# A change to a kernel

A Trainium2 kernel in raw Bass. Each change is traced through the code before it is run; then its result is given, and at the end why.

## The inputs

From the reference program:

~~~python
kernel_name = 'mk_decoder_preln_d4_seqx_r8_42da43'
~~~

The reference program's inputs, by name, type and shape:

~~~text
x: float32 [128, 64, 128]
ctx_1024: float32 [128, 64, 128]
mask_Bx1xSxS2_bf0: bool [128, 1, 64, 64]
L0_attn_Wq: float32 [128, 128]
L0_attn_Wk: float32 [128, 128]
L0_attn_Wv: float32 [128, 128]
L0_attn_Wo: float32 [128, 128]
L0_attn_bo: float32 [128]
L0_attn_Aq: float32 [16, 128]
L0_attn_Bq: float32 [128, 16]
L0_attn_Ak: float32 [16, 128]
L0_attn_Bk: float32 [128, 16]
L0_attn_Av: float32 [16, 128]
L0_attn_Bv: float32 [128, 16]
L0_attn_Ao: float32 [16, 128]
L0_attn_Bo: float32 [128, 16]
L0_xattn_w_q: float32 [128, 128]
L0_xattn_b_q: float32 [128]
L0_xattn_w_k: float32 [128, 128]
L0_xattn_b_k: float32 [128]
L0_xattn_w_v: float32 [128, 128]
L0_xattn_b_v: float32 [128]
L0_xattn_w_o: float32 [128, 128]
L0_xattn_b_o: float32 [128]
L0_ffn_gate_weight: float32 [64, 128]
L0_ffn_e_bias: float32 [64]
L0_ffn_w1: float32 [64, 64, 128]
L0_ffn_w2: float32 [64, 128, 64]
L0_ffn_w3: float32 [64, 64, 128]
L0_ffn_shared_gate: float32 [128, 128]
L0_ffn_shared_up: float32 [128, 128]
L0_ffn_shared_down: float32 [128, 128]
L1_attn_qkv_w: float32 [384, 128]
L1_attn_qkv_b: float32 [384]
L1_attn_proj_w: float32 [128, 128]
L1_attn_proj_b: float32 [128]
L1_attn_rel_pos_emb: float32 [255, 128]
L1_xattn_Wq: float32 [128, 128]
L1_xattn_bq: float32 [128]
L1_xattn_Wk: float32 [128, 128]
L1_xattn_bk: float32 [128]
L1_xattn_Wv: float32 [128, 128]
L1_xattn_bv: float32 [128]
L1_xattn_gamma: float32 [128]
L1_xattn_beta: float32 [128]
L1_ffn_w_gate: float32 [512, 128]
L1_ffn_w_up: float32 [512, 128]
L1_ffn_w_down: float32 [128, 512]
L2_attn_wq: float32 [128, 128]
L2_attn_wk: float32 [32, 128]
L2_attn_wv: float32 [32, 128]
L2_attn_wo: float32 [128, 128]
L2_xattn_wq: float32 [128, 128]
L2_xattn_wk: float32 [128, 128]
L2_xattn_wv: float32 [128, 128]
L2_xattn_wo: float32 [128, 128]
L2_xattn_bo: float32 [128]
L2_ffn_gate_w: float32 [16, 128]
L2_ffn_up_w: float32 [16, 512, 128]
L2_ffn_up_b: float32 [16, 512]
L2_ffn_gw: float32 [16, 512, 128]
L2_ffn_gb: float32 [16, 512]
L2_ffn_down_w: float32 [16, 128, 512]
L2_ffn_down_b: float32 [16, 128]
L2_ffn_sh_gate_w: float32 [256, 128]
L2_ffn_sh_up_w: float32 [256, 128]
L2_ffn_sh_down_w: float32 [128, 256]
L3_attn_Wq: float32 [128, 128]
L3_attn_bq: float32 [128]
L3_attn_Wk: float32 [8, 128]
L3_attn_Wv: float32 [8, 128]
L3_attn_bv: float32 [8]
L3_attn_Wo: float32 [128, 128]
L3_attn_bo: float32 [128]
L3_xattn_wq_w: float32 [128, 128]
L3_xattn_wq_b: float32 [128]
L3_xattn_wk_w: float32 [128, 128]
L3_xattn_wk_b: float32 [128]
L3_xattn_wv_w: float32 [128, 128]
L3_xattn_wv_b: float32 [128]
L3_xattn_wo_w: float32 [128, 128]
L3_xattn_wo_b: float32 [128]
L3_xattn_ln_g: float32 [128]
L3_xattn_ln_b: float32 [128]
L3_ffn_Wq: float32 [128, 128]
L3_ffn_Wk: float32 [128, 128]
L3_ffn_Wv: float32 [128, 128]
L3_ffn_Wo: float32 [128, 128]
L3_ffn_g1: float32 [128]
L3_ffn_b1: float32 [128]
L3_ffn_g2: float32 [128]
L3_ffn_b2: float32 [128]
L3_ffn_Wg: float32 [128, 8]
L3_ffn_W1: float32 [8, 128, 64]
L3_ffn_W2: float32 [8, 64, 128]
~~~

## The kernel

This version passes the check below. Parts that the changes do not touch are left out, as marked.

~~~python
from contextlib import ExitStack, contextmanager
import numpy as np
import concourse.bass as bass
from concourse import mybir
F32 = mybir.dt.float32
U8 = mybir.dt.uint8
U32 = mybir.dt.uint32
I32 = mybir.dt.int32
BF16 = mybir.dt.bfloat16
ALU = mybir.AluOpType
ACT = mybir.ActivationFunctionType
AX = mybir.AxisListType
P = 128
D = 128
S = 64
B = 128
T = B * S
TILES = T // P
QUADS = TILES // 4
QW = 4 * P
# ... lines 21 to 50 left out
def lasting_semaphores(k, new):
# ... lines 52 to 59 left out
    k.f_xn = new("f_xn")
    k.f_xT_psum = new("f_xT_psum")
    k.f_xT = new("f_xT")
# ... lines 63 to 85 left out
    k.b_xq_done = new("b_xq_done")
    k.b_xr_done = new("b_xr_done")
    k.b_pause_h = new("b_pause_h")
    k.b_pause_x = new("b_pause_x")
    k.f_neg = new("f_neg")
    k.f_nmr = new("f_nmr")
    k.b_scaled = new("b_scaled")
    k.b_down = new("b_down")
    k.b_hscaled = new("b_hscaled")
    k.b_res = new("b_res")
    k.b_gate = new("b_gate")
    k.b_xT = new("b_xT")
    k.b_hT = new("b_hT")
    k.bit_loaded = new("bit_loaded")
def dense_moe_semaphores(k, new):
    k.m_chain = new("m_chain")
    k.m_gate = new("m_gate")
    k.m_less = new("m_less")
    k.m_exp = new("m_exp")
    k.m_hidden = new("m_hidden")
    k.m_hT_psum = new("m_hT_psum")
    k.m_h_done = new("m_h_done")
    k.m_held = new("m_held")
    k.m_down = new("m_down")
    k.m_res = new("m_res")
    k.m_hT = new("m_hT")
def routed_semaphores(k, new):
    k.x_out_ready = [new("x_out0"), new("x_out1")]
    k.w_out_ready = [new("w_out0"), new("w_out1")]
    k.score_ready = new("score_ready")
    k.f_neg = new("f_neg")
    k.f_nmr = new("f_nmr")
    k.sig_ready = new("sig_ready")
    k.down_ready = new("down_ready")
    k.gated_ready = new("gated_ready")
    k.up_ready = new("up_ready")
    k.hidden_ready = new("hidden_ready")
    k.res_ready = new("res_ready")
    k.gate_ready = new("gate_ready")
    k.logit_ready = new("logit_ready")
    k.spill_ready = new("spill_ready")
    k.zero_ready = new("zero_ready")
    k.counts_out = new("counts_out")
    k.row64_ready = new("row64_ready")
    k.cum_ready = [new("cum0"), new("cum1")]
    k.step_done = new("step_done")
    k.cols_done = new("cols_done")
    k.shift_done = new("shift_done")
    k.ends_le = new("ends_le")
    k.row_psum = new("row_psum")
    k.row_cmp = new("row_cmp")
    k.row_tile = new("row_tile")
    k.row_sum = new("row_sum")
    k.tokenchain_ready = new("tokenchain_ready")
    k.reload_ready = new("reload_ready")
    k.pause_gather = new("pause_gather")
    k.pause_add = new("pause_add")
def small_experts_semaphores(k, new):
    k.r_chain = new("r_chain")
    k.r_group = new("r_group")
    k.r_selected = new("r_selected")
    k.r_w_raw = new("r_w_raw")
    k.r_cum = new("r_cum")
    k.r_cum_psum = new("r_cum_psum")
    k.e_y = new("e_y")
    k.e_index = new("e_index")
    k.e_xT_psum = new("e_xT_psum")
    k.e_col = new("e_col")
    k.e_scaled = new("e_scaled")
    k.e_added = new("e_added")
    k.e_sindex = new("e_sindex")
    k.e_sig = new("e_sig")
    k.e_gated = new("e_gated")
    k.e_h3 = new("e_h3")
    k.e_hid = new("e_hid")
    k.e_xT = new("e_xT")
    k.e_h1 = new("e_h1")
    k.e_w_ready = [new(f"e_w{b}") for b in range(4)]
    k.e_x_ready = [new(f"e_x{b}") for b in range(4)]
def large_experts_semaphores(k, new):
# ... lines 166 to 171 stand in the diff
    k.c_psum = new("c_psum")
    k.c_chain2 = new("c_chain2")
    k.c_total = new("c_total")
    k.g_biased = new("g_biased")
    k.g_index = new("g_index")
    k.g_xT_psum = new("g_xT_psum")
    k.g_col = new("g_col")
    k.g_scaled = new("g_scaled")
    k.g_added = [new("g_added0"), new("g_added1")]
    k.g_sindex = new("g_sindex")
    k.g_y = new("g_y")
    k.g_silu = new("g_silu")
    k.g_up = new("g_up")
    k.g_hid = new("g_hid")
    k.g_xT = new("g_xT")
    k.g_gate = new("g_gate")
    k.g_w_ready = [new("g_w0"), new("g_w1")]
    k.g_x_ready = [new("g_x0"), new("g_x1")]
class Kernel:
    pass
@contextmanager
def phase(k, *makers):
    handles = []
    k.phases += 1
    def new(name):
        handles.append(k.nc.alloc_semaphore(name=f"{name}_phase{k.phases}"))
        return handles[-1]
    for semaphores in makers:
        semaphores(k, new)
    yield
    k.nc.clear_and_free_semaphores(handles)
    k.nc.all_engine_barrier()
def tile_pipeline(eng, step, depth, count=TILES, unroll=2):
    lead = -(-depth // unroll) * unroll
    rounds = count // unroll
    for it in range(lead):
        step(it, it % unroll, count)
    with eng.Fori(lead // unroll, rounds) as group:
        for u in range(unroll):
            step(unroll * group + u, u, None)
    for it in range(unroll * rounds, count + depth - 1):
        step(it, it % unroll, count)
def ends_free(it, par):
    return it - par + 2
def active(it, back, ends):
    return ends is None or 0 <= it - back < ends
def positive(value):
    return not isinstance(value, int) or value > 0
NB = 3
CHAINS = [["L0_attn", "L0_xattn"], ["L1_attn", "L1_xattn"], ["L2_attn", "L2_xattn"], ["L3_attn", "L3_xattn", "L3_ffn"]]
def signals(name):
    names = ["mv_part", "mean_done", "mv_done", "var_done", "rstd_done", "nmr_done", "xn_done", "kT_done", "xT_done",
             "kblock_done", "first_rows", "s2_psum", "exp_done", "v_done", "o_psum", "on_done"]
    if name in CROSS:
        names += ["ctx_loaded", "loads_passed"]
    if name != "L1_xattn":
        names += ["oT_done", "y_read"]
    if name != "L3_xattn":
        names += ["low_rows", "s1_psum", "mT_done", "max_raw", "max_rest", "max_done", "inv_done"]
    if name in OUT_BIAS or name in POST_NORM:
        names += ["bias_done"]
    if name in POST_NORM:
        names += ["held_done", "post_mv_part", "post_mean_done", "post_mv_done", "post_var_done", "post_rstd_done",
                  "post_nmr_done", "post_scaled", "post_gained", "post_done"]
    if name == "L1_xattn":
        names += ["guard_pause", "v_raw", "v_high_done", "v_low_done", "guard_done", "max_guarded", "sum_done", "z_stored", "z_loaded",
                  "post_sum"]
    if name == "L3_xattn":
        names += ["mask_done"]
    if name == "L3_ffn":
        names += ["pre_mv_part", "pre_mv_done", "pre_var_done", "pre_rstd_done", "pre_held"]
    return names
PRENORM = 2
def depth_of(name):
    return {"L1_xattn": 12, "L3_xattn": 10}.get(name, 8)
def mix_back(name):
    return 6 if name == "L1_xattn" else 5
def post_back(name):
    return {"L1_xattn": 9, "L3_xattn": 7}[name]
def upto(it, back, ends, count=TILES):
# ... lines 252 to 320 left out
        for it in range(at, self.total + (depth or depth_of(self.names[-1])) - 1):
            step(it, it % NB)
def after(eng, c, signal, it, back, each=1):
# ... lines 324 to 331 left out
def moment(name, signal, it, back, later=0):
# ... lines 333 to 372 left out
        tile_pipeline(sp, step, depth_of(name), unroll=NB)
# ... lines 374 to 376 left out
def attention_pool(k, pool, c):
    nc = k.nc
    def step(it, par):
# ... lines 380 to 396 left out
        both = c.paired(it)
# ... lines 398 to 446 left out
        if norm is not None:
            name, xt = norm.name, stream_of(k, norm.name)[:, norm.columns()]
            after(pool, c, "held_done" if name == "L1_xattn" else "xn_done", it, 1)
            if name in POST_NORM:
                kept = k.held[:, norm.columns()]
# ... lines 452 to 459 left out
def stream_of(k, name):
    return k.held if name == "L3_ffn" else k.x
# ... lines 462 to 474 left out
def attention_pe(k, pe, c):
# ... lines 476 to 479 left out
    def add_rows(part, bank, keys, bk):
        if part.name == "L1_attn":
            pick, table = k.ident, (k.relposT if keys else k.relpos)[:, 512 * bk:512 * bk + 512]
# ... lines 483 to 522 left out
    def mix(part, buf, hh):
        for u in range(2):
            h = 8 * u + hh
            at = head_pos(h // GH, h % GH)
            for b in range(2):
                r = 1 - b if part.softmax and u else b
                rows = slice(S * r, S * r + S)
                mm = nc.tensor.matmul(k.ps_o[S * b:S * b + S, u, S * hh:S * hh + S],
                                      k.probT[rows, buf, at:at + S],
# ... lines 532 to 534 left out
    def step(it, par):
# ... lines 536 to 543 left out
        mm = None
# ... lines 545 to 557 left out
        if turn is not None:
            after(pe, c, "on_done", it, 6)
            mm = nc.tensor.transpose(k.ps_oT, k.o[:, b6, :], k.ident)
        if mm is not None:
            mm.then_inc(c.yv_psum, 1)
        mm = None
# ... lines 564 to 585 left out
        if norm is not None:
            after(pe, c, "xn_done", it, 1)
            mm = nc.tensor.transpose(k.ps_xT, k.xn[:, b1, :], k.ident)
# ... lines 589 to 634 left out
def attention_act(k, act, c):
    nc = k.nc
    def step(it, par):
# ... lines 638 to 642 left out
        if turn is not None:
# ... lines 644 to 647 left out
            nc.scalar.activation(k.oT[:, b6, :], k.ps_oT, ACT.Copy).then_inc(turn.did["oT_done"], 1)
        if value is not None and value.name not in VALUE_BIAS:
# ... lines 650 to 652 left out
            nc.scalar.activation(values(k, b3), heads_of(k.ps_v), ACT.Copy).then_inc(value.did["v_done"], 1)
        if norm is not None or project is not None or soft is not None:
            act.wait_ge(c.front_psum, c.fronts(it))
        if soft is not None:
            nc.scalar.activation(k.mT[:, b4, :], k.ps_mT, ACT.Copy).then_inc(soft.did["mT_done"], 1)
        if norm is not None:
# ... lines 659 to 663 left out
            else:
                if not norm.cross:
                    nc.scalar.activation(k.xnT[:, b1, P:P + S], k.ps_xT[:, 0:S], ACT.Copy)
                nc.scalar.activation(k.xnT[:, b1, 0:P], k.ps_xT, ACT.Copy).then_inc(norm.did["xT_done"], 1)
        if project is not None:
# ... lines 669 to 671 left out
            else:
                nc.scalar.activation(k.qT[:, b2, :], k.ps_q, ACT.Copy)
# ... lines 674 to 676 left out
            else:
                nc.scalar.activation(k.kT[:, b2, :], k.ps_k, ACT.Copy).then_inc(project.did["kT_done"], 1)
        if start is not None:
# ... lines 680 to 684 left out
            if start.name == "L1_xattn":
                nc.scalar.activation(k.held[:, start.columns()], k.x[:, start.columns()], ACT.Identity,
                                     scale=k.rstd[:, par, 0:1], bias=k.nmr[:, par, 0:1]).then_inc(start.did["held_done"], 1)
        if plain is not None:
            after(act, c, "o_psum", it, 5)
            nc.scalar.activation(k.o[:, b5, :].rearrange("p (u h d) -> p u h d", u=2, d=HD),
                                 mixed(k)[:, :, :, 0:HD], ACT.Copy).then_inc(plain.did["on_done"], 1)
# ... lines 692 to 697 left out
        if soft is not None:
            after(act, c, "s2_psum", it, 4)
            nc.scalar.activation(k.probT[:, b4, :], k.s2.rearrange("p c n -> p (c n)"), ACT.Exp).then_inc(
                soft.did["guard_done" if soft.name == "L1_xattn" else "exp_done"], 1)
    c.run(act, step)
def attention_dve(k, dve, c):
    nc = k.nc
    def post_sums(part, back, it, par):
        name, buf = part.name, (par - back) % NB
        post, kept = k.post[:, buf, :], k.held[:, part.columns()]
# ... lines 708 to 723 left out
    def joint_sums(start, part, back, it, par):
# ... lines 725 to 728 left out
        nc.vector.tensor_tensor(post, k.z[:, par, :], k.held[:, part.columns()], ALU.add).then_inc(part.did["post_sum"], 1)
# ... lines 730 to 753 left out
    def step(it, par):
# ... lines 755 to 762 left out
        if early is not None:
            buf = (par + PRENORM - 1) % NB
            after(dve, c, "pre_rstd_done", it, 1 - PRENORM)
            nc.vector.tensor_scalar(k.held[:, early.columns()], k.x[:, early.columns()], k.pre[:, buf, 0:1],
                                    k.pre[:, buf, 3:4], ALU.subtract, ALU.mult).then_inc(early.did["pre_held"], 1)
        both = c.paired(it)
# ... lines 769 to 781 left out
        if value is not None and value.name in VALUE_BIAS:
# ... lines 783 to 815 left out
        if guard is not None:
            after(dve, c, "guard_done", it, 5)
            nc.vector.tensor_scalar(k.probT[:, b5, :], k.probT[:, b5, :], 0.0, None,
# ... lines 819 to 850 left out
        if plain is not None:
# ... lines 852 to 857 left out
            nc.vector.tensor_tensor(k.probT[:, b4, :].rearrange("p (h s) -> p h s", h=HEADS),
# ... lines 859 to 889 left out
        self.before, self.length, self.passed = tile * length, length, 0
# ... lines 891 to 897 left out
def bitlinear_weights(k, ps):
    nc = k.nc
    with nc.Block() as block:
# ... lines 901 to 904 left out
        def _(dve):
# ... lines 906 to 911 left out
            nc.vector.tensor_copy(k.ident_bf[:, :], k.ident).then_inc(k.bw_sum, 1)
# ... lines 913 to 948 left out
def quad_moments(k, dve, m, stream, it, par):
    nc, g = k.nc, m * TILES + 4 * it
    if positive(it - 1):
        dve.wait_ge(k.f_xn, g - 4)
# ... lines 953 to 958 left out
def bitlinear_pass(k, ps, m):
# ... lines 960 to 968 left out
    with nc.Block() as block:
# ... lines 970 to 993 left out
        def _(dve):
            def step(it, par, ends):
# ... lines 996 to 1004 left out
                if active(it, 1, ends):
# ... lines 1006 to 1008 left out
                    dve.wait_ge(k.f_xn, m * TILES + 4 * t + 4)
# ... lines 1010 to 1046 left out
        def _(pe):
# ... lines 1048 to 1063 left out
            def step(it, par, ends):
# ... lines 1065 to 1084 left out
                if active(it, 1, ends):
# ... lines 1086 to 1089 left out
                    for q in range(4):
                        mm = nc.tensor.transpose(ps[:, 4, 0:QW // 2].bitcast(BF16)[:, q * P:(q + 1) * P],
# ... lines 1092 to 1095 left out
        def _(act):
            def step(it, par, ends):
# ... lines 1098 to 1113 left out
                if active(it, 3, ends):
                    t = it - 3
                    for q in range(4):
# ... lines 1117 to 1119 left out
                        nc.scalar.activation(k.b_hqT[:, q, :], ps[:, [5, 7][q % 2], 0:INNER // 2].bitcast(BF16),
                                             ACT.Copy).then_inc(k.b_hT, 1)
                if active(it, 0, ends):
# ... lines 1123 to 1125 left out
                    nc.scalar.activation(k.pause_act[:, 0:1], k.eps[:, 0:1], ACT.Copy)
                    for q in range(4):
                        nc.scalar.activation(k.b_xn[:, par, q * P:(q + 1) * P], k.x[:, bass.ds((4 * it + q) * P, P)],
                                             ACT.Identity, scale=k.q_rstd[:, par, q:q + 1],
                                             bias=k.q_nmr[:, par, q:q + 1]).then_inc(k.f_xn, 1)
                if active(it, 1, ends):
# ... lines 1132 to 1135 left out
                    nc.scalar.activation(k.b_xqT[:, b, :], ps[:, 4, 0:QW // 2].bitcast(BF16), ACT.Copy).then_inc(k.b_xT, 1)
# ... lines 1137 to 1139 left out
def dense_moe_pass(k, ps, m):
    nc = k.nc
    GL = 15
    front = k.tf(m) * TILES
    def hT_bank(q):
        return ps[:, 4 + q % 2, :]
    with nc.Block() as block:
        @block.sync
        def _(sp):
            def step(it, par, ends):
                if active(it, 2, ends):
                    t = it - 2
                    sp.wait_ge(k.m_res, t + 1)
                    sp.dma_start(k.d["out"][bass.ds(t * QW, QW), :].rearrange("(q p) c -> p q c", p=P),
                                 k.x[:, bass.ds(t * QW, QW)].rearrange("p (q c) -> p q c", q=4)).then_inc(k.stored, 16)
# ... lines 1155 to 1163 left out
        def _(dve):
# ... lines 1165 to 1207 left out
            def step(it, par, ends):
                if active(it, 0, ends):
                    quad_stats(k, dve, m, k.held, it, par)
                if active(it, 0, ends):
                    if positive(front + 4 * it - 4):
                        dve.wait_ge(k.f_xT_psum, front + 4 * it - 4)
                    quad_norm(k, dve, m, k.held, it, par, k.q_xn[:, par, :])
# ... lines 1215 to 1226 left out
                if active(it, 2, ends):
                    t = it - 2
                    xt = k.x[:, bass.ds(t * QW, QW)]
                    nc.vector.tensor_tensor(xt, xt, k.held[:, bass.ds(t * QW, QW)], ALU.add).then_inc(k.m_held, 1)
# ... lines 1231 to 1235 left out
        def _(pe):
            def transposes(t, q):
# ... lines 1238 to 1240 left out
                for c in range(4):
                    mm = nc.tensor.transpose(hT_bank(q)[:, c * P:(c + 1) * P], k.m_h[q][:, c * P:(c + 1) * P], k.ident)
# ... lines 1243 to 1251 left out
            def step(it, par, ends):
                if active(it, 1, ends):
                    t, b = it - 1, 1 - par
                    pe.wait_ge(k.f_xT, front + 4 * t + 4)
                    for q in range(4):
                        mm = nc.tensor.matmul(ps[:, 7, ME * q:ME * (q + 1)], k.q_xnT[:, b, q * P:(q + 1) * P],
                                              k.moe_gate[:, :], start=True, stop=True)
                    mm.then_inc(k.m_gate, 1)
                    for q in range(4):
                        if positive(4 * t + q - 3):
                            pe.wait_ge(k.m_h_done, 4 * t + q - 3)
                        nc.tensor.matmul(ps[:, q, :], k.q_xnT[:, b, q * P:(q + 1) * P], k.moe_w1[:, :], start=True,
                                         stop=True).then_inc(k.m_hidden, 1)
                if active(it, 0, ends):
                    pe.wait_ge(k.f_xn, m * TILES + 4 * it + 4)
                    if positive(front + 4 * it):
                        pe.wait_ge(k.f_xT, front + 4 * it)
                    if positive(GL * (it - 1) + 1):
                        pe.wait_ge(k.m_chain, GL * (it - 1) + 1)
                    for q in range(4):
                        mm = nc.tensor.transpose(ps[:, 7, q * P:(q + 1) * P], k.q_xn[:, par, q * P:(q + 1) * P], k.ident)
                    mm.then_inc(k.f_xT_psum, 4)
# ... lines 1274 to 1282 left out
        def _(act):
            def step(it, par, ends):
# ... lines 1285 to 1288 left out
                if active(it, 0, ends):
                    act.wait_ge(k.f_xT_psum, front + 4 * it + 4)
                    if positive(4 * (it - 1)):
                        act.wait_ge(k.m_hidden, 4 * (it - 1))
                    nc.scalar.activation(k.q_xnT[:, par, :], ps[:, 7, :], ACT.Identity, scale=k.norm_cols[:, 2:3],
                                         bias=k.norm_cols[:, 3:4]).then_inc(k.f_xT, 4)
                if active(it, 2, ends):
                    t = it - 2
                    for q in range(4):
# ... lines 1298 to 1300 left out
                        nc.scalar.activation(k.m_hTs[q], hT_bank(q), ACT.Copy).then_inc(k.m_hT, 1)
            tile_pipeline(act, step, 3, count=QUADS)
class Routed:
    def __init__(self, name, experts, blocks, shared, scratch):
        self.name = name
        self.E = experts
# ... lines 1307 to 1311 left out
def quad_stats(k, dve, m, stream, it, par):
    nc, g = k.nc, m * TILES + 4 * it
    if positive(g - 4):
        dve.wait_ge(k.f_xn, g - 4)
# ... lines 1316 to 1324 left out
def quad_pool(k, pool, m, it, par):
    nc, g = k.nc, m * TILES + 4 * it
    pool.wait_ge(k.f_var, g + 4)
    if positive(g - 4):
        pool.wait_ge(k.f_xn, g - 4)
    nc.gpsimd.tensor_tensor(k.q_rstd[:, par, :], k.q_vareps[:, par, :], k.half_power[:, 0:1].broadcast_to([P, 4]),
                            ALU.pow).then_inc(k.f_rstd, 4)
def quad_norm(k, dve, m, stream, it, par, out):
    nc, g = k.nc, m * TILES + 4 * it
    dve.wait_ge(k.f_rstd, g + 4)
    for q in range(4):
        nc.vector.tensor_scalar(out[:, q * P:(q + 1) * P], stream[:, bass.ds((4 * it + q) * P, P)],
                                k.q_meanvar[:, par, q, 0:1], k.q_rstd[:, par, q:q + 1], ALU.subtract,
                                ALU.mult).then_inc(k.f_xn, 1)
def route_pass(k, ps, m, r):
    nc = k.nc
    E = r.E
    CL = 56
    GL = 1
    front = k.tf(m) * TILES
# ... lines 1345 to 1347 left out
    with nc.Block() as block:
        @block.gpsimd
        def _(pool):
# ... lines 1351 to 1366 left out
            def groups(t, b):
                pool.wait_ge(k.score_ready, t + 1)
                if positive(t - 1):
                    pool.wait_ge(k.r_chain, CL * (t - 1))
                nc.gpsimd.tensor_tensor(by_tile(k.r_sfc2[:, b, :]), by_tile(k.r_score[:, b, :]),
                                        k.e_bias[:, :].rearrange("p (o e) -> p o e", o=1).broadcast_to([P, 4, E]),
                                        ALU.add).then_inc(k.r_group, 1)
            def weigh(t, b):
                pool.wait_ge(k.r_selected, t + 1)
                if positive(8 * (t - b)):
                    pool.wait_ge(k.w_out_ready[b], 8 * (t - b))
                nc.gpsimd.tensor_tensor(k.r_w[:, b, :], k.r_score[:, b, :], k.r_sel[:, b, :],
# ... lines 1379 to 1388 left out
        def _(sp):
            def step(it, par, ends):
                if active(it, 1, ends):
                    t, b = it - 1, 1 - par
                    rows = r.table[bass.ds(4 * t * P, 4 * P), :].rearrange("(q p) c -> p q c", p=P)
                    sp.wait_ge(k.f_xn, m * TILES + 4 * t + 4)
                    sp.dma_start(rows[:, :, 0:D], k.q_xn[:, b, :].rearrange("p (q c) -> p q c", q=4)
                                 ).then_inc(k.x_out_ready[b], 16)
                if active(it, 2, ends):
# ... lines 1398 to 1400 left out
                    sp.dma_start(rows[:, :, D:D + E], k.r_w[:, b, 0:4 * E].rearrange("p (q e) -> p q e", q=4)
                                 ).then_inc(k.w_out_ready[b], 16)
                if active(it, 3, ends):
                    sp.wait_ge(k.res_ready, it - 2)
                    sp.dma_start(k.x_dram[bass.ds((it - 3) * QW, QW), :].rearrange("(q p) c -> p q c", p=P),
                                 k.x[:, bass.ds((it - 3) * QW, QW)].rearrange("p (q c) -> p q c", q=4)
# ... lines 1407 to 1409 left out
            for b in range(2):
                sp.wait_ge(k.x_out_ready[b], 8 * QUADS)
                sp.wait_ge(k.w_out_ready[b], 8 * QUADS)
        @block.vector
        def _(dve):
            nc.vector.memset(k.r_carry[:, :], 0.0).then_inc(k.r_cum, 1)
            def stats(it, par):
                g = m * TILES + 4 * it
                if positive(it - 1):
                    dve.wait_ge(k.f_xn, g - 4)
# ... lines 1420 to 1430 left out
            def residual(t):
                dve.wait_ge(k.down_ready, t + 1)
                xt = k.x[:, bass.ds(t * QW, QW)]
                nc.vector.tensor_tensor(xt, xt, ps[:, 6, :], ALU.add).then_inc(k.res_ready, 1)
            def route(t, b):
# ... lines 1436 to 1473 left out
                for q in range(4):
                    nc.vector.max(k.r_top[:, 8 * q:8 * q + 8], sfc[:, E * q:E * (q + 1)]).then_inc(k.r_chain, 1)
# ... lines 1476 to 1478 left out
                for q in range(4):
                    nc.vector.match_replace(left[:, E * q:E * (q + 1)], k.r_top[:, 8 * q:8 * q + 8],
                                            sfc[:, E * q:E * (q + 1)], LOWEST).then_inc(k.r_chain, 1)
# ... lines 1482 to 1494 left out
                nc.vector.scalar_tensor_tensor(by_tile(w), by_tile(w), ROUTE_SCALE,
                                               k.r_sum[:, 4:8].rearrange("p (q o) -> p q o", o=1).broadcast_to([P, 4, E]),
# ... lines 1497 to 1507 left out
        def _(pe):
            def step(it, par, ends):
                if active(it, 1, ends):
                    t, b = it - 1, 1 - par
                    xT = k.q_xnT[:, b, :]
                    pe.wait_ge(k.f_xT, front + 4 * t + 4)
                    if positive(t):
                        pe.wait_ge(k.score_ready, t)
                    for q in range(4):
                        mm = nc.tensor.matmul(ps[:, 4, E * q:E * (q + 1)], xT[:, q * P:(q + 1) * P], k.router[r.name][:, :],
                                              start=True, stop=True)
                    mm.then_inc(k.logit_ready, 1)
                if active(it, 3, ends):
                    t, b = it - 3, 1 - par
                    pe.wait_ge(k.r_selected, t + 1)
                    pe.wait_ge(k.r_cum, 2 * t + 1)
                    for q in range(4):
                        mm = nc.tensor.matmul(ps[0:E, 5, q * P:QW], k.r_sel[:, b, E * q:E * (q + 1)],
                                              k.consts[:, C_UPPER:C_UPPER + QW - q * P], start=q == 0, stop=q == 3,
                                              skip_group_check=True)
                    mm.then_inc(k.r_cum_psum, 1)
                if active(it, 0, ends):
                    pe.wait_ge(k.f_xn, m * TILES + 4 * it + 4)
                    if positive(front + 4 * it):
                        pe.wait_ge(k.f_xT, front + 4 * it)
                    for q in range(4):
                        mm = nc.tensor.transpose(ps[:, 7, q * P:(q + 1) * P], k.q_xn[:, par, q * P:(q + 1) * P], k.ident)
                    mm.then_inc(k.f_xT_psum, 4)
                if active(it, 2, ends):
                    t, b = it - 2, par
                    pe.wait_ge(k.hidden_ready, t + 1)
                    if positive(t):
                        pe.wait_ge(k.res_ready, t)
                    for q in range(4):
                        mm = nc.tensor.matmul(ps[:, 6, q * P:(q + 1) * P], hidden[:, b, q * P:(q + 1) * P],
                                              k.sh_down[r.name][:, 0, :], start=True, stop=True)
                    mm.then_inc(k.down_ready, 1)
                if active(it, 1, ends):
                    t = it - 1
                    if positive(t):
                        pe.wait_ge(k.sig_ready, t)
                    nc.tensor.matmul(ps[:, 0, :], k.sh_gate[r.name][:, 0:P], xT, start=True, stop=True).then_inc(k.gate_ready, 1)
                    if positive(t):
                        pe.wait_ge(k.hidden_ready, t)
                    nc.tensor.matmul(ps[:, 2, :], k.sh_up[r.name][:, 0:P], xT, start=True, stop=True).then_inc(k.up_ready, 1)
            tile_pipeline(pe, step, 4, count=QUADS)
        @block.scalar
        def _(act):
            def step(it, par, ends):
                if active(it, 0, ends):
                    act.wait_ge(k.f_nmr, it + 1)
                    if positive(8 * (it - par)):
                        act.wait_ge(k.x_out_ready[par], 8 * (it - par))
                    if positive(front + 4 * it - 4):
                        act.wait_ge(k.f_xT_psum, front + 4 * it - 4)
                    nc.scalar.activation(k.pause_act[:, 0:1], k.eps[:, 0:1], ACT.Copy)
                    for q in range(4):
                        nc.scalar.activation(k.q_xn[:, par, q * P:(q + 1) * P], k.x[:, bass.ds((4 * it + q) * P, P)],
                                             ACT.Identity, scale=k.q_rstd[:, par, q:q + 1],
                                             bias=k.q_nmr[:, par, q:q + 1]).then_inc(k.f_xn, 1)
                if active(it, 1, ends):
                    t, b = it - 1, 1 - par
                    act.wait_ge(k.logit_ready, t + 1)
                    if positive(t - 1):
                        act.wait_ge(k.r_w_raw, t - 1)
                    nc.scalar.activation(k.r_score[:, b, 0:4 * E], ps[:, 4, 0:4 * E], ACT.Sigmoid).then_inc(k.score_ready, 1)
                if active(it, 3, ends):
                    t = it - 3
                    act.wait_ge(k.r_cum_psum, t + 1)
                    act.wait_ge(k.r_cum, 2 * t + 1)
                    nc.scalar.activation(k.held[0:E, bass.ds(t * QW, QW)], ps[0:E, 5, :], ACT.Identity,
                                         bias=k.r_carry[0:E, 0:1]).then_inc(k.r_cum, 1)
                    act.wait_ge(k.r_cum, 2 * t + 2)
                    nc.scalar.activation(k.r_carry[0:E, 0:1], ps[0:E, 5, QW - 1:QW], ACT.Identity,
                                         bias=k.r_carry[0:E, 0:1]).then_inc(k.r_cum, 1)
                if active(it, 0, ends):
                    act.wait_ge(k.f_xT_psum, front + 4 * it + 4)
                    if positive(it - 1):
                        act.wait_ge(k.up_ready, it - 1)
                    nc.scalar.activation(k.q_xnT[:, par, :], ps[:, 7, :], ACT.Copy).then_inc(k.f_xT, 4)
                if active(it, 1, ends):
                    t, b = it - 1, 1 - par
                    act.wait_ge(k.gate_ready, t + 1)
                    if positive(t - 1):
                        act.wait_ge(k.down_ready, t - 1)
                    nc.scalar.activation(hidden[:, b, :], ps[:, 0, :], ACT.Silu).then_inc(k.sig_ready, 1)
            tile_pipeline(act, step, 4, count=QUADS)
def score_pass(k, ps, m, r):
    nc = k.nc
    E = r.E
    front = k.tf(m) * TILES
    scoreT = k.prob[0:E, :, QW:2 * QW]
    with nc.Block() as block:
        @block.gpsimd
        def _(pool):
            def step(it, par, ends):
                if active(it, 0, ends):
                    quad_scale(k, pool, m, it, par)
            tile_pipeline(pool, step, 3, count=QUADS)
        @block.sync
        def _(sp):
            def step(it, par, ends):
                if active(it, 1, ends):
                    t, b = it - 1, 1 - par
                    rows = r.table[bass.ds(4 * t * P, 4 * P), :].rearrange("(q p) c -> p q c", p=P)
# ... lines 1613 to 1623 stand in the diff
            tile_pipeline(sp, step, 3, count=QUADS)
            for b in range(2):
                sp.wait_ge(k.x_out_ready[b], 8 * QUADS)
                sp.wait_ge(k.w_out_ready[b], 8 * QUADS)
                sp.wait_ge(k.s_out_ready[b], 8 * QUADS)
# ... lines 1629 to 1681 stand in the diff
                        act.wait_ge(k.x_out_ready[par], 8 * (it - par))
                    if positive(it - 1):
                        act.wait_ge(k.f_xT_psum, front + 4 * it - 4)
                    nc.scalar.activation(k.pause_act[:, 0:1], k.eps[:, 0:1], ACT.Copy)
                    for q in range(4):
# ... lines 1687 to 1695 stand in the diff
    W = T // 8
    FC = r.FC
    CC = 7
    cap = float(r.NB * P)
    score, work, work2, cum = k.prob[:, 0, :], k.prob[:, 1, :], k.probT[:, 0, :], k.probT[:, 1, :]
    chunk, earlier = k.consts[:, C_CHUNK:C_CHUNK + P], k.consts[:, C_EARLIER:C_EARLIER + P]
    hidden = [h[:, 0:FC * QW].rearrange("p (c n) -> p c n", c=FC) for h in (k.relpos, k.relposT)]
    with nc.Block() as block:
        @block.sync
        def _(sp):
            sp.dma_start(score, k.score_dram.rearrange("e (c n) -> (e c) n", c=8)).then_inc(k.c_io, 16)
            def step(it, par, ends):
                if active(it, 2, ends):
                    t = it - 2
                    sp.wait_ge(k.res_ready, t + 1)
                    sp.dma_start(k.x_dram[bass.ds(t * QW, QW), :].rearrange("(q p) c -> p q c", p=P),
                                 k.x[:, bass.ds(t * QW, QW)].rearrange("p (q c) -> p q c", q=4)
                                 ).then_inc(k.spill_ready, 16)
            tile_pipeline(sp, step, 3, count=QUADS)
            sp.wait_ge(k.c_io, 16)
            sp.wait_ge(k.spill_ready, 16 * QUADS)
        @block.gpsimd
        def _(pool):
            nc.gpsimd.memset(k.c_thr[:, 0, :], 0.0).then_inc(k.c_zero, 1)
        @block.vector
        def _(dve):
            dve.wait_ge(k.c_zero, 1)
            dve.wait_ge(k.c_io, 16)
            thr, cand, reached, best = k.c_thr[:, 0, :], k.c_cand[:, :], k.c_reached[:, :], k.c_best[:, :]
            def step(it, par, ends):
                if active(it, 0, ends):
                    count = Count(it, CC)
                    nc.vector.tensor_tensor(cand.bitcast(I32), thr.bitcast(I32).broadcast_to([P, 3]),
                                            k.bits[:, bass.ds(3 * it, 3)], ALU.bitwise_or).then_inc(k.c_chain, 1)
                    dve.wait_ge(k.c_chain, count.next())
                    for j in range(3):
                        nc.vector.tensor_scalar(k.c_work[:, j, :], score, cand[:, j:j + 1], None, ALU.is_ge, ALU.add,
                                                accum_out=k.c_count[:, j:j + 1]).then_inc(k.c_chain, 1)
                        counted = count.next()
                    dve.wait_ge(k.c_chain, counted)
                if active(it, 1, ends):
                    t, b = it - 1, 1 - par
                    dve.wait_ge(k.sig_ready, t + 1)
                    dve.wait_ge(k.up_ready, t + 1)
                    nc.vector.tensor_tensor(hidden[b], hidden[b], ps[:, 3:3 + FC, :], ALU.mult).then_inc(k.hidden_ready, 1)
                if active(it, 2, ends):
                    t = it - 2
                    dve.wait_ge(k.down_ready, t + 1)
                    xt = k.x[:, bass.ds(t * QW, QW)]
                    nc.vector.tensor_tensor(xt, xt, ps[:, 5, :], ALU.add).then_inc(k.res_ready, 1)
                if active(it, 0, ends):
                    dve.wait_ge(k.c_psum, it + 1)
                    nc.vector.scalar_tensor_tensor(reached, ps[:, 0, 0:3], cap, cand, ALU.is_ge,
                                                   ALU.mult).then_inc(k.c_chain, 1)
                    dve.wait_ge(k.c_chain, count.next())
                    nc.vector.tensor_reduce(best, reached, AX.X, ALU.max).then_inc(k.c_chain, 1)
                    dve.wait_ge(k.c_chain, count.next())
                    nc.vector.tensor_tensor(thr, thr, best, ALU.max).then_inc(k.c_chain, 1)
                    dve.wait_ge(k.c_chain, count.next())
                    assert count.passed == CC
            tile_pipeline(dve, step, 3, count=QUADS)
            count = Count(0, 99)
            nc.vector.tensor_scalar(work, score, thr, None, ALU.is_gt, ALU.add, accum_out=k.c_count[:, 3:4]).then_inc(k.c_chain2, 1)
            dve.wait_ge(k.c_chain2, count.next())
            nc.vector.tensor_scalar(work2, score, thr, None, ALU.is_equal, ALU.add, accum_out=k.c_count[:, 4:5]).then_inc(k.c_chain2, 1)
            dve.wait_ge(k.c_chain2, count.next())
            nc.vector.tensor_tensor_scan(cum, work2, work2, 0.0, ALU.add, ALU.max).then_inc(k.c_chain2, 1)
            dve.wait_ge(k.c_chain2, count.next())
            dve.wait_ge(k.c_psum, QUADS + 2)
            nc.vector.tensor_scalar(k.c_count[:, 5:6], ps[:, 0, 4:5], -cap, None, ALU.add).then_inc(k.c_chain2, 1)
            dve.wait_ge(k.c_chain2, count.next())
            nc.vector.tensor_tensor(k.c_count[:, 6:7], k.c_count[:, 5:6], ps[:, 0, 5:6], ALU.add).then_inc(k.c_chain2, 1)
            dve.wait_ge(k.c_chain2, count.next())
            nc.vector.tensor_scalar(cum, cum, k.c_count[:, 6:7], 0.0, ALU.add, ALU.is_le).then_inc(k.c_chain2, 1)
            dve.wait_ge(k.c_chain2, count.next())
            nc.vector.tensor_tensor(work2, work2, cum, ALU.mult).then_inc(k.c_chain2, 1)
            dve.wait_ge(k.c_chain2, count.next())
            nc.vector.tensor_tensor(work, work, work2, ALU.add).then_inc(k.c_chain2, 1)
            dve.wait_ge(k.c_chain2, count.next())
            nc.vector.tensor_tensor_scan(cum, work, work, 0.0, ALU.add, ALU.max).then_inc(k.c_chain2, 1)
# ... lines 1776 to 1781 left out
        def _(pe):
            def step(it, par, ends):
                if active(it, 0, ends):
                    pe.wait_ge(k.c_chain, CC * it + 4)
                    nc.tensor.matmul(ps[:, 0, 0:3], chunk, k.c_count[:, 0:3], start=True, stop=True).then_inc(k.c_psum, 1)
                    xT = k.held[:, bass.ds(it * QW, QW)]
# ... lines 1788 to 1824 left out
def find_slots(k, ps, r):
    nc = k.nc
    E, NB = r.E, r.NB
    ROWS = TILES + 1
    CW = E * P
    half = min(E, 32)
    halves = [(e, e + half) for e in range(0, E, half)]
    if NB == 1:
        counts = k.held[0:E, :]
        here, ahead = k.x[:, 0:CW], k.held[:, 0:CW]
        wide = k.held[:, 0:2 * half * P].bitcast(BF16)
        steps = [k.probT[:, 0:2, :].rearrange("p b n -> p (b n)").bitcast(BF16), wide[:, 0:half * P]]
        after = [k.prob[:, :, :].rearrange("p b n -> p (b n)").bitcast(BF16), wide[:, half * P:2 * half * P]]
        after = [a[:, 0:half * P] for a in after]
        steps = [a[:, 0:half * P] for a in steps]
    else:
        counts = k.probT[:, 1, :]
        here, ahead = k.x[:, 0:CW], k.x[:, CW:2 * CW]
        steps = [k.prob[:, 0, :].bitcast(BF16)[:, 0:CW]]
        after = [k.held[:, :].bitcast(BF16)[:, 0:CW * NB]]
    parts = E if NB == 1 else P
    by_head = [a.rearrange("p (e t) -> p e t", t=P) for a in (here, ahead)]
    steps = [a.rearrange("p (e t) -> p e t", t=P) for a in steps]
    after = [a.rearrange("p (e b t) -> p e b t", b=NB, t=P) for a in after]
# ... lines 1849 to 1851 left out
    with nc.Block() as block:
        @block.sync
        def _(sp):
            rows = k.cum_dram[0:E * TILES, :].rearrange("(p n) t -> p (n t)", p=parts)
# ... lines 1856 to 1862 left out
            tiles = k.cum_dram[0:E * TILES, :].rearrange("(e n) t -> n e t", n=TILES)
# ... lines 1864 to 1900 left out
        def _(act):
            for g in range(len(groups)):
# ... lines 1903 to 1906 left out
                nc.scalar.activation(k.row_le[:, g % 2, :, P - 1:P], bank[:, :, P - 1:P], ACT.Copy).then_inc(k.row_tile, 1)
        @block.vector
        def _(dve):
# ... lines 1910 to 1933 left out
            for i, (first, last) in enumerate(halves):
# ... lines 1935 to 1938 left out
                if NB > 1:
                    for b in range(NB):
                        nc.vector.tensor_scalar(k.slot_ends[0:ROWS, 0:E, b:b + 1], by_head[0][0:ROWS, 0:E, P - 1:P],
# ... lines 1942 to 1957 left out
def small_experts(k, ps, r):
    nc = k.nc
    E, F = r.E, 64
# ... lines 1961 to 1973 left out
    with nc.Block() as block:
        @block.sync
        def _(sp):
# ... lines 1977 to 1983 left out
            tile_pipeline(sp, step, 5, count=E, unroll=4)
        @block.gpsimd
        def _(pool):
# ... lines 1987 to 2008 left out
            tile_pipeline(pool, step, 5, count=E, unroll=4)
            pool.wait_ge(k.e_added, 16 * E)
        @block.vector
        def _(dve):
# ... lines 2013 to 2041 left out
            tile_pipeline(dve, step, 5, count=E, unroll=4)
        @block.tensor
        def _(pe):
            def step(it, u, ends):
                par = u % 2
                if active(it, 3, ends):
# ... lines 2048 to 2051 left out
                    nc.tensor.transpose(ps[:, 4, 0:P], xe[:, v, 0:D], k.ident).then_inc(k.e_xT_psum, 1)
# ... lines 2053 to 2066 left out
            tile_pipeline(pe, step, 5, count=E, unroll=4)
        @block.scalar
        def _(act):
            def step(it, u, ends):
                par = u % 2
                if active(it, 3, ends):
# ... lines 2073 to 2076 left out
                    nc.scalar.activation(xeT[:, b, :], ps[:, 4, 0:P], ACT.Copy).then_inc(k.e_xT, 1)
# ... lines 2078 to 2080 left out
                    nc.scalar.activation(sig[:, b, :], ps[0:F, 0, 0:P], ACT.Sigmoid).then_inc(k.e_sig, 1)
            tile_pipeline(act, step, 5, count=E, unroll=4)
def large_experts(k, ps, r):
# ... lines 2084 to 2087 left out
    steps = r.E * r.NB * P // H
    w = k.held[:, 0:2 * WC].rearrange("p (b n) -> p b n", b=2)
    hid = k.held[:, 2 * WC:2 * WC + 2 * NC * H].rearrange("p (b c n) -> p b c n", b=2, c=NC)
# ... lines 2091 to 2099 left out
    with nc.Block() as block:
# ... lines 2101 to 2183 left out
        def _(pe):
            def step(it, u, ends):
                par = u % 2
                if active(it, 2, ends):
# ... lines 2188 to 2192 left out
                    for q in range(4):
                        mm = nc.tensor.transpose(ps[:, 4, q * P:(q + 1) * P], xg[:, b, q, 0:D], k.ident)
# ... lines 2195 to 2219 left out
        def _(act):
            def step(it, u, ends):
                par = u % 2
                if active(it, 2, ends):
# ... lines 2224 to 2228 left out
                    nc.scalar.activation(xgT[:, b, :], ps[:, 4, :], ACT.Copy).then_inc(k.g_xT, 1)
# ... lines 2230 to 2249 left out
def background_loads(k, sp, d, routed, stages):
# ... lines 2251 to 2258 left out
    for name in routed:
        loads += [(k.sh_gate[name][:, :], d[f"sh_gate_{name}"]), (k.sh_up[name][:, :], d[f"sh_up_{name}"]),
                  (k.sh_down[name][:, :, :], d[f"sh_down_{name}"]), (k.router[name][:, :], d[f"router_{name}"])]
# ... lines 2262 to 2267 left out
def build(nc, d, stages):
    k = Kernel()
    k.nc, k.d, k.phases, k.x_loads = nc, d, 0, 0
    with ExitStack() as ctx:
# ... lines 2272 to 2276 left out
        k.held = sb("held", [P, TILES * D])
# ... lines 2278 to 2303 left out
        k.prob = sb("prob", [P, 2, HEADS * S])
        k.probT = sb("probT", [P, NB, HEADS * S])
# ... lines 2306 to 2327 left out
        k.bit_raw = k.held[:, 0:3 * INNER].rearrange("p (w n) -> p w n", w=3)
# ... lines 2329 to 2341 left out
        k.b_h = k.held[:, 0:8 * INNER].rearrange("p (b q n) -> p b q n", b=2, q=4)
        k.magic = sb("magic", [P, 1])
        k.wide = k.probT[:, 0:2, :]
        k.halves = k.kblock[:, 0:2, :, :].rearrange("p b c n -> p b (c n)")
        k.b_xn = k.probT[:, 0:2, 0:QW]
        k.b_xq = k.probT[:, 0:2, QW:QW + QW // 2].bitcast(BF16)
        k.b_xqT = k.probT[:, 0:2, QW + QW // 2:2 * QW].bitcast(BF16)
        k.b_hq = k.held[:, 8 * INNER:12 * INNER].bitcast(BF16).rearrange("p (b q n) -> p b q n", b=2, q=4)
# ... lines 2350 to 2359 left out
        k.m_h = [k.relpos[:, 0:QW], k.relpos[:, QW:2 * QW], kb[:, 0, :], kb[:, 1, :]]
        k.m_hTs = [k.probT[:, b, h * QW:(h + 1) * QW] for b in range(2) for h in range(2)]
# ... lines 2362 to 2365 left out
        k.router = {"L0_ffn": sb("router0", [P, 64]), "L2_ffn": sb("router2", [P, 16])}
        k.bits = sb("bits", [P, 3 * QUADS], I32)
        k.r_score = sb("r_score", [P, 2, 256])
# ... lines 2369 to 2391 left out
        k.q_xn = k.prob[:, :, 0:QW]
        k.q_xnT = k.prob[:, :, QW:2 * QW]
# ... lines 2394 to 2398 left out
        k.row_le = k.probT[:, 2, :].rearrange("p (b u t) -> p b u t", b=2, u=4)
# ... lines 2400 to 2415 left out
        k.score_dram = dram("score_dram", (16, T))
# ... lines 2417 to 2423 left out
        ps = ctx.enter_context(nc.psum_tensor("ps", [P, 8, 512], F32))
        k.ident = k.consts[:, C_ID:C_ID + P]
# ... lines 2426 to 2439 left out
        with nc.Block() as block:
# ... lines 2441 to 2465 left out
            def _(pe):
# ... lines 2467 to 2471 left out
                for a in range(4):
                    nc.tensor.transpose(ps[0:HEADS, 1, a * P:(a + 1) * P], k.rel_table[:, a, :],
                                        k.ident).then_inc(k.rel_psum, 1)
            @block.scalar
            def _(act):
                act.wait_ge(k.rel_psum, 4)
                nc.scalar.activation(k.rel_tableT[:, :], ps[0:HEADS, 1, 0:4 * P], ACT.Copy).then_inc(k.rel_T, 1)
            @block.vector
            def _(dve):
# ... lines 2481 to 2494 left out
                nc.vector.tensor_copy(k.ident_bf[:, :], k.ident).then_inc(k.lora_done, 1)
# ... lines 2496 to 2550 left out
def constants():
# ... lines 2552 to 2569 left out
    c[:, C_UPPER + P:C_UPPER + QW] = 1.0
# ... lines 2571 to 2651 left out
~~~

## The check

Each version is built for the chip and then run in the instruction-level simulator with its race detector on. The run must end, and the outputs must be finite and agree with the reference within bounds. A version can fail by a data race, a semaphore race, a deadlock, NaN or inf, wrong values, a read of memory that it has not written, or a refusal by the build. The simulator fills memory that was never written with NaN and refuses most reads of bytes that still belong to an earlier tile. The race detector takes semaphore waits and drains, with what follows from them, as order. Queue order serves between TensorE's matmuls and transposes, except in the row-tile case below; on another engine it does not order a compute instruction's write after an earlier compute instruction's read, whatever the distance. It also counts as data races, when nothing orders them, two engines on one PSUM bank and 32-partition quadrant, reads included; two matmuls from different row tiles of one tiling mode into one bank and quadrant; and two Pool instructions in which different Q7 cores both read or both write the same 16 partitions, the cores being counted from each operand's start partition. A wait on an engine's compute instruction covers its earlier compute instructions. Most reads of SBUF or PSUM bytes last written under another tensor's name are refused, padding included.

## Change 1, to the kernel above

~~~diff
--- before.py
+++ after.py
@@ -166,6 +166,7 @@
     k.s_out_ready = [new("s_out0"), new("s_out1")]
     k.r_scoreT = new("r_scoreT")
     k.r_logitT = new("r_logitT")
+    k.xT_held = new("xT_held")
     k.c_io = new("c_io")
     k.c_zero = new("c_zero")
     k.c_chain = new("c_chain")
@@ -1613,11 +1614,11 @@
                     sp.wait_ge(k.f_xn, m * TILES + 4 * t + 4)
                     sp.dma_start(rows[:, :, 0:D], k.q_xn[:, b, :].rearrange("p (q c) -> p q c", q=4)
                                  ).then_inc(k.x_out_ready[b], 16)
-                    sp.wait_ge(k.r_scoreT, t + 1)
-                    sp.dma_start(k.score_dram[:, bass.ds(t * QW, QW)], scoreT[:, b, :]).then_inc(k.s_out_ready[b], 16)
                 if active(it, 2, ends):
                     t, b = it - 2, par
                     rows = r.table[bass.ds(4 * t * P, 4 * P), :].rearrange("(q p) c -> p q c", p=P)
+                    sp.wait_ge(k.r_scoreT, t + 1)
+                    sp.dma_start(k.score_dram[:, bass.ds(t * QW, QW)], scoreT[:, b, :]).then_inc(k.s_out_ready[b], 16)
                     sp.wait_ge(k.score_ready, t + 1)
                     sp.dma_start(rows[:, :, D:D + E], k.r_score[:, b, 0:4 * E].rearrange("p (q e) -> p q e", q=4)
                                  ).then_inc(k.w_out_ready[b], 16)
@@ -1629,53 +1630,48 @@
         @block.vector
         def _(dve):
             def step(it, par, ends):
-                if active(it, 2, ends):
-                    t, b = it - 2, par
-                    dve.wait_ge(k.logit_ready, t + 1)
-                    if positive(8 * (t - b)):
-                        dve.wait_ge(k.w_out_ready[b], 8 * (t - b))
-                    nc.vector.tensor_copy(k.r_score[:, b, 0:4 * E], ps[:, b, 0:4 * E]).then_inc(k.score_ready, 1)
                 if active(it, 0, ends):
                     quad_moments(k, dve, m, k.x, it, par)
+                if active(it, 1, ends):
+                    t, b = it - 1, 1 - par
+                    dve.wait_ge(k.f_xT_psum, front + 4 * t + 4)
+                    nc.vector.tensor_copy(k.held[:, bass.ds(t * QW, QW)], ps[:, 6 + b, :]).then_inc(k.xT_held, 1)
             tile_pipeline(dve, step, 3, count=QUADS)
         @block.tensor
         def _(pe):
             def step(it, par, ends):
+                if active(it, 1, ends):
+                    t, b = it - 1, 1 - par
+                    pe.wait_ge(k.f_xn, m * TILES + 4 * t + 4)
+                    if positive(t - 1):
+                        pe.wait_ge(k.f_xT, front + 4 * t - 4)
+                        pe.wait_ge(k.xT_held, t - 1)
+                    for q in range(4):
+                        mm = nc.tensor.transpose(ps[:, 6 + b, q * P:(q + 1) * P], k.q_xn[:, b, q * P:(q + 1) * P], k.ident)
+                    mm.then_inc(k.f_xT_psum, 4)
                 if active(it, 2, ends):
                     t, b = it - 2, par
-                    pe.wait_ge(k.r_scoreT, t + 1)
-                    if positive(t - 1):
-                        pe.wait_ge(k.score_ready, t - 1)
-                    for q in range(4):
-                        mm = nc.tensor.matmul(ps[:, b, E * q:E * (q + 1)], scoreT[:, b, q * P:(q + 1) * P], k.ident[0:E, 0:E],
-                                              start=True, stop=True)
-                    mm.then_inc(k.logit_ready, 1)
-                if active(it, 1, ends):
-                    t, b = it - 1, 1 - par
                     pe.wait_ge(k.f_xT, front + 4 * t + 4)
                     if positive(t - 1):
                         pe.wait_ge(k.r_scoreT, t - 1)
-                    nc.tensor.matmul(ps[0:E, 2 + b, :], k.router[r.name][:, :], k.held[:, bass.ds(t * QW, QW)], start=True,
+                    nc.tensor.matmul(ps[0:E, 2 + b, :], k.router[r.name][:, :], k.q_xnT[:, b, :], start=True,
                                      stop=True).then_inc(k.r_logitT, 1)
-                if active(it, 0, ends):
-                    pe.wait_ge(k.f_xn, m * TILES + 4 * it + 4)
-                    if positive(it - 1):
-                        pe.wait_ge(k.f_xT, front + 4 * it - 4)
-                    for q in range(4):
-                        mm = nc.tensor.transpose(ps[:, 6 + par, q * P:(q + 1) * P], k.q_xn[:, par, q * P:(q + 1) * P], k.ident)
-                    mm.then_inc(k.f_xT_psum, 4)
+                    if positive(t - 1):
+                        pe.wait_ge(k.score_ready, t - 1)
+                    for q in range(4):
+                        mm = nc.tensor.matmul(ps[:, b, E * q:E * (q + 1)], k.q_xnT[:, b, q * P:(q + 1) * P],
+                                              k.router[r.name][:, :], start=True, stop=True)
+                    mm.then_inc(k.logit_ready, 1)
             tile_pipeline(pe, step, 3, count=QUADS)
         @block.scalar
         def _(act):
             def step(it, par, ends):
                 if active(it, 1, ends):
                     t, b = it - 1, 1 - par
-                    act.wait_ge(k.r_logitT, t + 1)
-                    if positive(8 * (t - b)):
-                        act.wait_ge(k.s_out_ready[b], 8 * (t - b))
+                    act.wait_ge(k.f_xT_psum, front + 4 * t + 4)
                     if positive(t - 1):
                         act.wait_ge(k.logit_ready, t - 1)
-                    nc.scalar.activation(scoreT[:, b, :], ps[0:E, 2 + b, :], ACT.Sigmoid).then_inc(k.r_scoreT, 1)
+                    nc.scalar.activation(k.q_xnT[:, b, :], ps[:, 6 + b, :], ACT.Copy).then_inc(k.f_xT, 4)
                 if active(it, 0, ends):
                     act.wait_ge(k.f_nmr, it + 1)
                     if positive(8 * (it - par)):
@@ -1687,9 +1683,16 @@
                         nc.scalar.activation(k.q_xn[:, par, q * P:(q + 1) * P], k.x[:, bass.ds((4 * it + q) * P, P)],
                                              ACT.Identity, scale=k.q_rstd[:, par, q:q + 1],
                                              bias=k.q_nmr[:, par, q:q + 1]).then_inc(k.f_xn, 1)
-                if active(it, 0, ends):
-                    act.wait_ge(k.f_xT_psum, front + 4 * it + 4)
-                    nc.scalar.activation(k.held[:, bass.ds(it * QW, QW)], ps[:, 6 + par, :], ACT.Copy).then_inc(k.f_xT, 4)
+                if active(it, 2, ends):
+                    t, b = it - 2, par
+                    act.wait_ge(k.r_logitT, t + 1)
+                    if positive(8 * (t - b)):
+                        act.wait_ge(k.s_out_ready[b], 8 * (t - b))
+                    nc.scalar.activation(scoreT[:, b, :], ps[0:E, 2 + b, :], ACT.Sigmoid).then_inc(k.r_scoreT, 1)
+                    act.wait_ge(k.logit_ready, t + 1)
+                    if positive(8 * (t - b)):
+                        act.wait_ge(k.w_out_ready[b], 8 * (t - b))
+                    nc.scalar.activation(k.r_score[:, b, 0:4 * E], ps[:, b, 0:4 * E], ACT.Sigmoid).then_inc(k.score_ready, 1)
             tile_pipeline(act, step, 3, count=QUADS)
 def choose_tokens(k, ps, r):
     nc = k.nc
~~~

### Trace

1. The diff, in order.
- Semaphores: `xT_held` is added beside `r_scoreT`.
- SP: the `score_dram` store from `scoreT[:, b, :]` moves from stage 1 to stage 2.
- DVE: the stage 2 copy of banks 0/1 into `r_score` goes, with its `logit_ready` and `w_out_ready` waits. A stage 1 copy of bank `6 + b` into `k.held` comes, incrementing `xT_held`.
- PE: the transposes into bank `6 + b` move to stage 1. The router matmuls move to stage 2 and read `k.q_xnT`, writing bank `2 + b` transposed and bank `b` token-major.
- ACT: stage 1 copies bank `6 + b` into `k.q_xnT[:, b, :]`. Stage 2 takes the sigmoid of bank `2 + b` into `scoreT` and of bank `b` into `r_score`. The old stage 0 copy into `held` goes.

2. The new semaphore. `xT_held` rises by 1 per quad on DVE only. PE waits for `t - 1` before transposing quad t, so quads 0..t-2 have been copied. For t=2 the value is 1, meaning quad 0, the previous user of bank 6. For t=3 it is 2, meaning quad 1 in bank 7. The last quad, t=15, waits for 14. The reuse of the bank by PE is covered against DVE, and `pe.wait_ge(k.f_xT, front + 4 * t - 4)` covers it against ACT. `new("xT_held")` allocates it in the same maker as `r_scoreT`, so the name exists. Nothing else increments it.

3. Can the pipeline stall? First trips:
- ACT it=0 writes `q_xn` quad 0. PE it=1 transposes quad 0. ACT it=1 copies it (`f_xT` +4), then writes `q_xn` quad 1.
- PE it=2 transposes quad 1, then runs both routers on quad 0. ACT it=2 copies quad 1 and writes quad 2 after `f_xT_psum` reaches front+4. It then takes both sigmoids of quad 0.
- PE it=3 needs `f_xT` front+4 and `xT_held` 1, then for the routers on t=1 only `f_xT` front+8. ACT it=3 needs `logit_ready` 1.
- SP it=2 stores quad 0 scores, and ACT at t=2 needs `s_out_ready[0]` 16 and `w_out_ready[0]` 16, both issued by then.

A middle trip, it=8, has the same shape: PE transposes t=7 after `xT_held` 6, and DVE made that copy at its it=7. The drain trips 16 and 17 run stages 1 and 2 with t=15. No cycle appears.

4. Who touches bank `6 + b` after the transposes? Two engines now do:
`dve.wait_ge(k.f_xT_psum, front + 4 * t + 4)` then `tensor_copy(k.held[...], ps[:, 6 + b, :])`;
`act.wait_ge(k.f_xT_psum, front + 4 * t + 4)` then `activation(k.q_xnT[:, b, :], ps[:, 6 + b, :], ...)`.
Both start from the same increment. Is there an indirect order between them? For t=0, bank 6, all four quadrants:
- DVE before ACT would require ACT's copy to wait on `xT_held`, or on something after it. ACT waits only on `f_xT_psum` and, when t > 1, on `logit_ready` t-1. Logits of quad t-2 depend on `f_xT` and on older scores. The newest `xT_held` value PE has waited for by then concerns older quads, never quad t.
- ACT before DVE would require DVE to wait on `f_xT` for this quad or on something behind it. `quad_moments` at it=1 is printed with a wait under `positive(it - 1)`, false here. At it=2 it waits for `f_xn` `g - 4`, the quads up to 0, which ACT issued before its copy of quad 1. The rest of `quad_moments` is left out, but the `f_xn` value it prints stops one quad short.
So two engines read one bank and quadrant unordered. The Trainium skill's page on PSUM says that ScalarE and VectorE reads of one bank × quadrant at once raise `PSUM_COLLISION`, reads against reads included. The check counts the pair as a data race. This stands on every trip from the first.

5. The buffers in `k.prob`. `k.q_xnT = k.prob[:, :, QW:2 * QW]` and `scoreT = k.prob[0:E, :, QW:2 * QW]` are the same columns, with partitions 0..E-1 shared. Formerly xT went to `k.held`, so the two did not meet. Now for t=0, b=0: PE reads `k.q_xnT[:, 0, :]` for the `r_logitT` matmul and then in four `logit_ready` matmuls. ACT waits `r_logitT` t+1 and writes `scoreT[:, 0, :]`, whereas its wait for `logit_ready` t+1 comes only after that write. The four token matmuls and the sigmoid write therefore overlap unordered on partitions 0..E-1, a second data race. It could also spoil the token-major scores.

6. The same alias against the store. SP reads `scoreT[:, b, :]` for quad t. ACT's copy of quad t+2 into `q_xnT[:, b, :]` waits on `f_xT_psum` and `logit_ready`, with `s_out_ready` waited only later, in stage 2 of quad t+2. For t=0, ACT at it=3 overwrites `prob[:, 0, QW:2QW]` with quad 2 while the store of quad 0 may still read. This is a third unordered pair.

7. Other operands. `q_xn[par]` is rewritten after `x_out_ready` and `f_xT_psum` front+4*it-4, so the transposes of quad it-2 are finished. The token matmul takes a 128×128 stationary and a moving `router` [P, E] operand. With E=16, implied by `score_dram` having 16 rows, it fills 64 columns of bank `b`, well inside a bank. Four `start=True` writes to disjoint columns accumulate nothing. Reuse of bank `b` by PE waits `score_ready` t-1, and bank `2 + b` waits `r_scoreT` t-1. Those counts fit two slots. `held` is written whole, 16 quads by 512 columns, before the block ends.

8. Weighing: no build refusal or deadlock is visible. The unordered DVE and ACT reads of bank `6 + b` hold on every schedule from quad 0, and the `scoreT`/`q_xnT` overlap adds SBUF races. Wrong values might follow from the overlap, but they rank behind the races. The forecast is that the race detector reports a data race.

Verdict before the run: it fails with a data race (chance of passing: 2 in 100).

### Result

The version failed with a data race.

~~~text
PsumBankConflict: PSUM bank conflict (core 0): Activation READ(ps) and the earlier DVE READ(ps) both use PSUM bank 6, partitions 0-31, and nothing orders them: the earlier instruction is DVE instruction #6764 and engine Activation is only synchronized with DVE instructions through #6754.
Prior Instruction I-22648 : DVE TensorCopy wait:S[f_xT_psum]>=68 out=[dt.float32@held_set:[[8192, 128], [1, 512]]] in=[dt.float32@ps_set+3072:[[4096, 128], [1, 512]]]  update:S[xT_held_phase6]++1
Current Instruction I-22932 : ACT Activation out=[dt.float32@prob_set+512:[[2048, 128], [1, 512]]] in=[dt.float32@ps_set+3072:[[4096, 128], [1, 512]], 0, 1, 0] func=ActivationFunctionType.Copy  update:S[f_xT]+=4
~~~

## Trying a fix

Step 4 found this: the DVE TensorCopy #6764 (`f_xT_psum` >= 68) and the Activation Copy both read bank 6. DVE must wait for `f_xT` instead. Steps 5 and 6 found the `prob` alias, which needs `logit_ready` before the `scoreT` write and `s_out_ready` before the `q_xnT` copy.

~~~diff
--- before.py
+++ after.py
@@ -1635,5 +1635,5 @@
                 if active(it, 1, ends):
                     t, b = it - 1, 1 - par
-                    dve.wait_ge(k.f_xT_psum, front + 4 * t + 4)
+                    dve.wait_ge(k.f_xT, front + 4 * t + 4)
                     nc.vector.tensor_copy(k.held[:, bass.ds(t * QW, QW)], ps[:, 6 + b, :]).then_inc(k.xT_held, 1)
             tile_pipeline(dve, step, 3, count=QUADS)
@@ -1672,4 +1672,6 @@
                     if positive(t - 1):
                         act.wait_ge(k.logit_ready, t - 1)
+                    if positive(8 * (t - b)):
+                        act.wait_ge(k.s_out_ready[b], 8 * (t - b))
                     nc.scalar.activation(k.q_xnT[:, b, :], ps[:, 6 + b, :], ACT.Copy).then_inc(k.f_xT, 4)
                 if active(it, 0, ends):
@@ -1687,8 +1689,6 @@
                     t, b = it - 2, par
                     act.wait_ge(k.r_logitT, t + 1)
-                    if positive(8 * (t - b)):
-                        act.wait_ge(k.s_out_ready[b], 8 * (t - b))
+                    act.wait_ge(k.logit_ready, t + 1)
                     nc.scalar.activation(scoreT[:, b, :], ps[0:E, 2 + b, :], ACT.Sigmoid).then_inc(k.r_scoreT, 1)
-                    act.wait_ge(k.logit_ready, t + 1)
                     if positive(8 * (t - b)):
                         act.wait_ge(k.w_out_ready[b], 8 * (t - b))
~~~

DVE now reads bank `6 + b` after ACT, and PE still waits for both. `scoreT` is written once PE has finished with that `q_xnT` buffer, and the buffer is refilled once its store has landed. The new waits look back: the copy at it=3 needs the store of quad 0, which SP issues in its step 2. No cycle shows. A fault in left-out lines, such as those of `quad_moments`, is the remaining risk; a pass is likely. Chance of passing: 88 in 100.

The patched version passed the check.

The pass confirms the patch as a whole. The two hunks for `k.prob` were not tested alone, and the patched version was not run on a chip. It cures the fault: DVE's read now follows ACT's. The "must" in the try is too strong: the other order, with ACT waiting for `xT_held` of this quad and DVE still waiting for `f_xT_psum`, would also keep the two reads apart. It gives up the overlap of those reads, and of the `scoreT` sigmoid with the token-major matmuls. DVE could instead wait for `f_xT` and read `k.q_xnT` in SBUF, if ACT then waits for `xT_held` of this quad before it writes `scoreT` into the same slot.

## Why change 1 failed

The rule is in the message and in the Trainium skill's page on PSUM: two engines on one bank and quadrant collide, reads included. In `score_pass` of the passing kernel ACT was the one engine that read banks 6 and 7.

A chip could be harmed too, if the two reads overlap in time: the PSUM page measured `PSUM_COLLISION`, status 1004 and mostly wrong read data for overlapping ScalarE and VectorE reads.

The trace in hindsight. The forecast before the run was right. Step 4 decided it, naming the pair, bank 6 and quad 0 that the message prints.

Step 3 is false in one place: for "`xT_held` 6" it says "DVE made that copy at its it=7". Value 6 means quads 0..5, and quad 5 is copied at it=6; it=7 copies quad 6.

The message does not show the faults of steps 5 and 6, but the code supports both. The patched version closes them with waits while `scoreT` and `k.q_xnT` still share columns of `k.prob`. Step 4 left unprinted lines of `quad_moments` open; the message settles that they order nothing here. Its "one quad short" counts only to quad t: ACT raises `f_xn` for quad t before it copies that quad, so only the `f_xn` of quad t+1, two quads beyond the printed value, would put DVE's read behind ACT's.

To carry over. When a change gives a PSUM bank and quadrant a second reader on another engine, look for an order between the two readers themselves, by a wait or a chain of waits; a shared wait on the producer, plus a wait by the next writer, leaves them free to collide.
